# A change to a kernel

A Trainium2 kernel in raw Bass. Each change is traced through the code before it is run; then its result is given, and at the end why.

## The inputs

The reference program's inputs, by name, type and shape:

~~~text
x: float32 [6250, 256]
src: int32 [100000]
dst: int32 [100000]
L0_gnn_W_self: float32 [256, 256]
L0_gnn_W_neigh: float32 [256, 256]
L0_gnn_b: float32 [256]
L0_ffn_gamma: float32 [256]
L0_ffn_beta: float32 [256]
L0_ffn_Wr: float32 [256, 8]
L0_ffn_br: float32 [8]
L0_ffn_W1: float32 [8, 256, 512]
L0_ffn_b1: float32 [8, 512]
L0_ffn_W2: float32 [8, 512, 256]
L0_ffn_b2: float32 [8, 256]
~~~

## The kernel

This version passes the check below. Parts that the changes do not touch are left out, as marked.

~~~python
import math
from contextlib import ExitStack
import concourse.bass as bass
from concourse import mybir
P = 128
F32 = mybir.dt.float32
I32 = mybir.dt.int32
U32 = mybir.dt.uint32
ALU = mybir.AluOpType
ACT = mybir.ActivationFunctionType
AX = mybir.AxisListType
EPS = 1e-5
GT = 4
GS = 4
LC = 7
CHUNKS = (3, *[LC] * 6, 4)
AHEAD = 5
XF = 3
XP = 6
XR = 9
XW = 3
XY = 6
CONSTS = 16
EMPTY = 18
SHARE = 17 * P
RAW = 6
DENSE_BLOCKS = (0, 3, 6, 9, 18, 27, 47)
DENSE_GAP = (1.25, 2.3)
MERGE_CLAIMS = ((28, 12), (32, 16), (36, 20), (40, 24), (44, 28))
LAST_CLAIM = 40
MERGES_BESIDE = (3, 3, 3, 2, 2, 2, 2, 2)
TILES_BEHIND = 2
MERGE_BUFFERS = 15
MERGE_SEMS = 4
STAGE_BUFFERS = 3
FIRST_LIST = 8
LIST_STEP = 4
FINISH_GAP = (3.45, 3.18)
TILE_GAP = 1.75
BLOCK_STEPS = {"turn": (0, 0), "copy": (1, 0), "product": (2, 1), "x1": (3, 1), "root": (3, 1), "normal": (4, 2),
               "store": (4, 2), "second": (5, 2), "turn_normal": (5, 3), "copy_normal": (6, 3), "router": (7, 4),
               "choose": (8, 4), "shares": (8, 4), "place": (9, 5), "slots": (10, 5), "count": (11, 6), "list": (12, 6),
               "scatter": (13, 7)}
TILE_STEPS = {"turn": (0, 0), "copy": (1, 0), "hidden": (2, 1), "bias": (3, 1), "gelu": (3, 1), "result": (4, 2),
              "weigh": (5, 2), "store": (7, 4), "add": (9, 5)}
DENSE_STEPS = {"hidden": (0, 0), "bias": (1, 0), "gelu": (1, 0), "result": (2, 1), "sum": (3, 1)}
def plan(NB, NG, NE):
    done_at = []
    for n in range(NB - 1):
        g = int((NG * GT * P * math.sqrt((NB - 1 - n) / NB) - 1024) // (GT * P))
        done_at.append(NG - 1 - max(g, 0))
    done_at.append(NG - 1)
    late = NB - 5
    block_at = {step: [] for step in BLOCK_STEPS}
    for n in range(NB):
        if n == NB - 1:
            first = NG + 1
        else:
            first = max(done_at[n] + 2, AHEAD + math.ceil(FINISH_GAP[0] * min(n, FIRST_LIST + LIST_STEP) + FINISH_GAP[1] * max(n - FIRST_LIST - LIST_STEP, 0)), block_at["turn"][-1] + 3 if n else 0)
        if n >= late:
            first = max(first, *(block_at[step][-1] - at[1] for step, at in BLOCK_STEPS.items()))
            if n == late:
                first = max(first, block_at["choose"][-1] + 1 - BLOCK_STEPS["product"][1])
        for step, at in BLOCK_STEPS.items():
            block_at[step].append(first + at[n >= late])
    placed = [n + 1 - sum(d <= n for d in DENSE_BLOCKS) for n in range(NB)]
    lists = []
    for n in [*range(FIRST_LIST, NB - 8, LIST_STEP), NB - 7, NB - 5]:
        lists.append((n, 2 * placed[n] - (NE - 1)))
    lists.append((NB - 3, 2 * placed[NB - 3] + NE * (P - 1) // P))
    runs, tight, list_of = [], [], []
    at = 0.0
    for d, n in enumerate(DENSE_BLOCKS):
        for e in range(NE):
            at = max(at + DENSE_GAP[FIRST_LIST + LIST_STEP <= n < late], block_at["copy_normal"][n] + 1)
            runs.append((at, False, NE * d + e))
    at = 0.0
    for c, (n, upto) in enumerate(lists):
        ready = max(block_at["scatter"][n], block_at["list"][n]) + 2
        for j in range(len(tight), upto):
            tight.append(c >= len(lists) - 5)
            if tight[-1]:
                gap = 1.0 if len(tight) > 1 and tight[-2] else TILE_STEPS["bias"][0] + 1 - TILE_STEPS["hidden"][1]
            at = max(at + (gap if tight[-1] else TILE_GAP), ready)
            list_of.append(c)
            runs.append((at + TILE_STEPS["hidden"][tight[-1]], True, j))
    for i in range(TILES_BEHIND):
        runs[i - TILES_BEHIND] = (NG + i, True, len(tight) - TILES_BEHIND + i)
    order = []
    dense_at = {step: [] for step in DENSE_STEPS}
    tile_at = {step: [] for step in TILE_STEPS}
    slot = 0
    for at, is_tile, i in sorted(runs):
        slot = max(slot + 1, math.ceil(at))
        order.append((is_tile, i))
        if is_tile:
            for step, off in TILE_STEPS.items():
                tile_at[step].append(slot - TILE_STEPS["hidden"][tight[i]] + off[tight[i]])
        else:
            for step, off in DENSE_STEPS.items():
                dense_at[step].append(slot + off[DENSE_BLOCKS[i // NE] >= late])
    tile_at["add"] = [max(tile_at["add"][:j + 1]) for j in range(len(tight))]
    merges = []
    at = 0
    claimed = [(lists[[n for n, _ in lists].index(n)][1], upto) for n, upto in MERGE_CLAIMS]
    for tiles, upto in (*claimed, (lists[-1][1] - NE, LAST_CLAIM), (lists[-1][1], NB - 3)):
        at = max(at, tile_at["add"][tiles - 1] + 4)
        for m in range(len(merges) and merges[-1][0] + 1, upto + 1):
            if m not in DENSE_BLOCKS:
                merges.append((m, tiles, at if tiles < lists[-1][1] - NE and at < NG else None))
                at += 2
    return done_at, block_at, dense_at, lists, tile_at, list_of, order, merges
def build(nc, x, src, dst, w_self, w_neigh, b_gnn, gamma, beta, w_r, b_r, w1, b1, w2, b2, out):
    NP, D = x.shape
    NB = NP // P
    NT = src.shape[1]
    NG = NT // GT
    DK = D // P
    NE, _, H = w1.shape
    HK = H // P
    R = D + 1
    NJ_ALL = (2 * NP + NE * (P - 1)) // P
    CAP = 3 * SHARE
    FILLS = NE * SHARE // (2 * P)
    first_of = [sum(CHUNKS[:c]) for c in range(len(CHUNKS) + 1)]
    LC_N = len(CHUNKS)
    assert CAP >= NP + P and NE * SHARE % (2 * P) == 0
    assert first_of[-1] == NB and NG % GS == 0 and NJ_ALL <= P and DK == 2 and NE == 8
    done_at, block_at, dense_at, lists, tile_at, list_of, order, merges = plan(NB, NG, NE)
    NJ = len(list_of)
    EARLY = NE * len(DENSE_BLOCKS)
    UNITS = EARLY + NJ
    STAGE_MERGES = len([at for n, tiles, at in merges if at is not None])
    merge_buffer = [i % STAGE_BUFFERS if i < STAGE_MERGES else (i - STAGE_MERGES) % MERGE_BUFFERS for i in range(len(merges))]
    merge_use = [merge_buffer[:i].count(merge_buffer[i]) for i in range(len(merges))]
    unit_of_tile = [order.index((True, j)) for j in range(NJ)]
    unit_of_dense = [order.index((False, u)) for u in range(EARLY)]
    rank = [n - sum(d < n for d in DENSE_BLOCKS) for n in range(NB)]
    for d, n in enumerate(DENSE_BLOCKS):
        assert n + 2 >= NB or dense_at["sum"][NE * d] < block_at["choose"][n + 2]
        assert d < 1 or dense_at["hidden"][NE * d - 1] <= block_at["copy_normal"][n]
    for step, of_tile in (("hidden", "hidden"), ("bias", "bias"), ("gelu", "gelu"), ("result", "result"), ("sum", "weigh")):
        slots_of = [tile_at[of_tile][i] if is_tile else dense_at[step][i] for is_tile, i in order]
        assert all(slots_of[i] < slots_of[i + 1] or order[i][0] and order[i + 1][0] and slots_of[i] == slots_of[i + 1]
                   for i in range(UNITS - 1))
    DENSE = max(block_at["router"][NB - 1], tile_at["hidden"][-1] + 1)
    END = max(tile_at["add"][-1] + 1, DENSE + NE + 1)
    table = nc.dram_tensor("feature_table", [NP, D], F32, kind="Internal").ap()
    expert_out = nc.dram_tensor("expert_out", [NE * CAP + EMPTY * P, D], F32, kind="Internal").ap()
    rows_tab = nc.dram_tensor("expert_rows", [NE * CAP + EMPTY * P, R], F32, kind="Internal").ap()
    def load_values(engine, row, most, **check):
        return nc.values_load_multi_w_load_instructions(row, engines=[engine], min_val=0, max_val=most, **check)[1]
    unchecked = {"skip_runtime_bounds_check_because": "worked out on the chip from node numbers, within these bounds"}
    with ExitStack() as ctx:
        def sb(name, shape, dt=F32):
            return ctx.enter_context(nc.sbuf_tensor(name, shape, dt))
        def sem(name):
            return ctx.enter_context(nc.semaphore(name))
        bank = [ctx.enter_context(nc.psum_tensor(f"bank{i}", [P, 512], F32)) for i in range(8)]
        turned_b, hidden_b, result_b, sums_b, product_b, small_b = bank[2:8]
        heap = sb("heap", [P, NB * D])
        xs = heap[:, :].rearrange("p (b d) -> p b d", b=NB)
        w2_sb = heap[:, 0:HK * NE * D].rearrange("p (k e d) -> p k e d", k=HK, e=NE)
        behind = HK * NE * D
        w1_of = [heap[:, behind + s * DK * H:behind + (s + 1) * DK * H].rearrange("p (k h) -> p k h", k=DK) for s in range(XW)]
        behind += XW * DK * H
        hid = [heap[:, behind + s * H:behind + (s + 1) * H].rearrange("p (k t) -> p k t", k=HK) for s in range(2)]
        assert behind + 2 * H <= NB * D
        agg = sb("agg", [P, NB + 1, D + 1])
        ring = sb("ring", [P, GS * GT, D + 1])
        onehot = sb("onehot", [P, GS, GT, P])
        onehot_flat = onehot[:, :, :, :].rearrange("p a b c -> p (a b c)")
        sums_again = onehot_flat[:, GT * P:GT * P + D]
        ws_sb = sb("ws_sb", [P, DK, D])
        wn_sb = sb("wn_sb", [P, DK, D])
        bg_sb = sb("bg_sb", [P, D])
        wr_sb = sb("wr_sb", [P, DK, NE])
        br_sb = sb("br_sb", [P, NE])
        gb_sb = sb("gb_sb", [P, 2, DK])
        b1_sb = sb("b1_sb", [P, NE, HK])
        b2_sb = sb("b2_sb", [P, NE, D])
        ident = sb("ident", [P, P])
        upper = sb("upper", [P, P])
        ones = sb("ones", [P, P])
        iota = sb("iota", [P, P])
        iota_p = sb("iota_p", [P, 1])
        slots_of = sb("slots_of", [P, NB, 2], I32)
        slot_1 = sb("slot_1", [P, 2], I32)
        slot_2 = sb("slot_2", [P, 2], I32)
        caps = sb("caps", [P, NE + 1])
        rows_128 = sb("rows_128", [1, P])
        half = sb("half", [P, 2])
        signs = sb("signs", [P, 2])
        eps_1 = sb("eps_1", [P, 1])
        eps_2 = sb("eps_2", [P, 1])
        empty_row = sb("empty_row", [P, R])
        src_sb = sb("src_sb", [P, NT], I32)
        dst_i = sb("dst_i", [P, NT], I32)
        inside = sb("inside", [P, NT])
        target = sb("target", [P, NT])
        idx = sb("idx", [P, 1], I32)
        base_i = sb("base_i", [P, NG], I32)
        block_i = sb("block_i", [1, NG], I32)
        in_first = sb("in_first", [P, NG])
        base_f = in_first[0:1, :]
        in_second = sb("in_second", [P, NG])
        n_missed = sb("n_missed", [P, 2])
        missed_i = sb("missed_i", [1, 1], I32)
        fine = sb("fine", [1, 2])
        claim = sb("claim", [1, NB - 1])
        stats = sb("stats", [P, NB, 6])
        mv = sb("mv", [P, NB, 2])
        rstd = sb("rstd", [P, NB])
        nmr = sb("nmr", [P, NB])
        xf = [sb(f"xf{s}", [P, D]) for s in range(XF)]
        ff = [sb(f"ff{s}", [P, D]) for s in range(XF)]
        rows = [sb(f"rows{s}", [P, 2, R]) for s in range(XP)]
        sums_t = [sb(f"sums_t{s}", [P, 2 * DK, P]) for s in range(2)]
        normal_t = [sb(f"normal_t{s}", [P, DK, P]) for s in range(2)]
        ninv = [sb(f"ninv{s}", [P, 1]) for s in range(2)]
        nstats = [sb(f"nstats{s}", [P, 6]) for s in range(2)]
        nmv = [sb(f"nmv{s}", [P, 2]) for s in range(2)]
        nscale = [sb(f"nscale{s}", [P, 1]) for s in range(2)]
        logits = [sb(f"logits{s}", [P, NE]) for s in range(2)]
        top = [sb(f"top{s}", [P, NE]) for s in range(2)]
        top_i = [sb(f"top_i{s}", [P, NE], U32) for s in range(2)]
# ... lines 227 to 265 left out
        small_in, dst_in, src_in, w2_in = (sem(n) for n in ("small_in", "dst_in", "src_in", "w2_in"))
        x_in = [sem(f"x_in{c}") for c in range(LC_N)]
        consts, agg_zero, ring_ones = (sem(n) for n in ("consts", "agg_zero", "ring_ones"))
        var_ready, root_ready, stats_ready, feat_ready = (sem(n) for n in ("var_ready", "root_ready", "stats_ready", "feat_ready"))
# ... lines 270 to 282 left out
                def one(n):
                    return sem(f"{name}_{n}")
                def ring_of(n, depth):
                    return [sem(f"{name}_{n}{s}") for s in range(depth if planned else 1)]
# ... lines 287 to 326 left out
            def nth(self, n):
                return rank[n] if self.planned else n
            def unit(self, j):
                return unit_of_tile[j] if self.planned else j
            def slot(self, n, depth):
                return n % depth if self.planned else 0
            def use(self, n, depth):
                return n // depth + 1 if self.planned else n + 1
            def freed(self, n, depth):
                return max(n - depth + 1, 0) if self.planned else n
# ... lines 337 to 342 left out
        LAST = NB - 1
        block = ctx.enter_context(nc.Block())
        def group_row(t, i):
            if GS <= t < RAW:
                return rows[2 * (t - GS) + i // 2][:, i % 2, :]
            return ring[:, (t if t < GS else t - RAW + GS) % GS * GT + i, :]
        def nodes(t, b):
            return t[bass.ds(b * P, P), :]
        def blocks_in(t, step, ahead=0):
            return [n for n in range(NB) if block_at[step][n] - ahead == t]
        def routed_in(t, step):
            return [n for n in blocks_in(t, step) if n < LAST and n not in DENSE_BLOCKS]
        def tiles_in(t, step, ahead=0):
            return [j for j in range(NJ) if tile_at[step][j] - ahead == t]
        def early_in(t, step, ahead=0):
            return [u for u in range(EARLY) if dense_at[step][u] - ahead == t]
        def merges_in(t, ahead=0):
            return [i for i in range(STAGE_MERGES) if merges[i][2] - ahead == t]
        def merges_beside(e):
            return range(STAGE_MERGES + sum(MERGES_BESIDE[:e]), min(STAGE_MERGES + sum(MERGES_BESIDE[:e + 1]), len(merges)))
        def tiles_put(hold, S, count):
            if S.planned:
                for k in range(2):
                    hold(S.y_put[k], 16 * ((count + 1 - k) // 2))
            else:
                hold(S.y_put[0], 16 * count)
        def x1_of(S, n):
            return agg[:, NB - 1 - n, 0:D] if S.planned else agg[:, bass.ds(n, 1), 0:D].rearrange("p o d -> p (o d)")
        def slots_at(S, n):
            return slots_of[:, NB - 1 - n, :] if S.planned else slot_1[:, :]
        def dense_in(t):
            return [e for e in range(NE) if DENSE + e == t]
        list_at = {n: c for c, (n, upto_n) in enumerate(lists)}
        @block.sync
        def _(sp):
            def hold(s, v):
                if isinstance(v, int) and v == 0:
                    return
                sp.wait_ge(s, v)
                if not isinstance(v, int):
                    sp.sem_inc(gate_sp, 1)
            sp.dma_start(dst_i[:, :], dst).then_inc(dst_in, 16)
            x_v, table_v = (t.rearrange("(b p) d -> p b d", p=P) for t in (x, table))
            sp.dma_start(src_sb[:, :], src).then_inc(src_in, 16)
            for c in range(0, LC_N, 2):
                s = slice(first_of[c], first_of[c + 1])
                sp.dma_start(xs[:, s, :], x_v[:, s, :]).then_inc(x_in[c], 16)
            for c in range(LC_N):
                s = slice(first_of[c], first_of[c + 1])
                sp.wait_ge(feat_ready, first_of[c + 1])
# ... lines 393 to 401 left out
            sp.dma_start(out[NP:NP + P, :], empty_row[:, 0:D]).then_inc(trash_out, 16)
            sp.wait_ge(table_out, 16 * LC_N)
            def load_nodes(S, n, b):
                s = S.slot(n, XF)
                hold(S.x1_set, S.freed(n, XF))
                sp.dma_start(xf[s][:, :], nodes(x, b)).then_inc(S.node_in[s], 16)
                sp.dma_start(ff[s][:, :], nodes(table, b)).then_inc(S.node_in[s], 16)
            def store_merged(i):
                k = merge_buffer[i]
                sp.wait_ge(merged, i + 1)
                sp.dma_start(nodes(out, NB - 1 - merges[i][0]), merge_b[k][:, 0:D]).then_inc(x_in[k] if k < STAGE_BUFFERS else d_out, 16)
            def all_placed(S, n):
                if S.planned:
                    for m in range(max(rank[n] - XP + 1, 0), rank[n] + 1):
                        sp.wait_ge(S.scattered[m % XP], 32 * (m // XP + 1))
                else:
                    sp.wait_ge(S.scattered[0], 32 * (n + 1))
            def close_lists(S, n_lists):
                sp.wait_ge(S.listed, n_lists)
                for e0 in range(0, NE, 4):
                    ends = load_values(mybir.EngineType.SP, end_i[0:1, e0:e0 + 4], NE * CAP - P, **unchecked)
                    for end in ends:
                        sp.dma_start(rows_tab[bass.ds(end, P), :], empty_row[:, :]).then_inc(S.ends_out, 16)
                sp.wait_ge(S.ends_out, 16 * NE)
            def load_early_w1(u):
                w = unit_of_dense[u] % XW
                hold(main.hidden, main.freed(unit_of_dense[u], XW))
                for k in range(DK):
                    sp.dma_start(w1_of[w][:, k, :], w1[u % NE, k * P:(k + 1) * P, :]).then_inc(main.w1_in[w], 16)
            def store_dense(d):
                sp.wait_ge(d_sum, 2 * NE * (d + 1))
                sp.dma_start(nodes(out, NB - 1 - DENSE_BLOCKS[d]), x1_of(main, DENSE_BLOCKS[d])).then_inc(d_out, 16)
            def load_rows(S, j):
                s = S.slot(j, XR)
                hold(S.y_set, S.freed(j, XR))
                at, = load_values(mybir.EngineType.SP, list_i[0:1, bass.ds(j, 1), 1], NE * CAP + (EMPTY - 1) * P, **unchecked)
                sp.dma_start(row[s][:, :], rows_tab[bass.ds(at, P), :]).then_inc(S.row_in[s], 16)
            def load_w1_of(S, j):
                w = S.slot(S.unit(j), XW)
                hold(S.hidden, S.freed(S.unit(j), XW))
                e, = load_values(mybir.EngineType.SP, list_i[0:1, bass.ds(j, 1), 0], NE - 1, **unchecked)
                for k in range(DK):
                    sp.dma_start(w1_of[w][:, k, :], w1[bass.ds(e, 1), k * P:(k + 1) * P, :].rearrange("o p h -> p (o h)")).then_inc(S.w1_in[w], 16)
            def store_rows(S, j):
                if S.planned:
                    tiles_put(hold, S, max(j - 1, 0))
                else:
                    hold(S.y_put[0], 16 * j)
                hold(S.y_set, j + 1)
                if S.planned and j == 0:
                    sp.wait_ge(trash_out, 16 * (FILLS + EMPTY + 1))
                at, = load_values(mybir.EngineType.SP, list_i[0:1, bass.ds(j, 1), 1], NE * CAP + (EMPTY - 1) * P, **unchecked)
                sp.dma_start(expert_out[bass.ds(at, P), :], y_out[S.slot(j, XY)][:, :]).then_inc(S.y_put[S.slot(j, 2)], 16)
            load_nodes(main, 0, NB - 1)
            seen = -1
            for t in range(END):
                if t in range(1, 2 * HK, 2):
                    k = t // 2
                    sp.wait_ge(summed, t)
                    sp.dma_start(w2_sb[:, k, :, :], w2[:, k * P:(k + 1) * P, :].rearrange("e p d -> p e d")).then_inc(w2_in, 16)
                if t == 2 * HK + 1:
                    sp.wait_ge(summed, t)
                    sp.dma_start(b1_sb[:, :, :], b1).then_inc(w2_in, 16)
                    sp.dma_start(b2_sb[:, :, :], b2.broadcast_to([P, NE * D]).rearrange("p (e d) -> p e d", e=NE)).then_inc(w2_in, 16)
                if 2 * HK + 2 <= t < 2 * HK + 2 + EMPTY:
                    i = t - (2 * HK + 2)
                    sp.dma_start(rows_tab[NE * SHARE + i * P:NE * SHARE + (i + 1) * P, :], empty_row[:, :]).then_inc(trash_out, 16)
                for i in range(FILLS):
                    if t == 2 * HK + 2 + i // 2:
                        two = expert_out[2 * P * i:2 * P * (i + 1), :].rearrange("(p c) d -> p c d", c=2)
                        sp.dma_start(two, empty_row[:, 0:D].unsqueeze(1).broadcast_to([P, 2, D])).then_inc(trash_out, 16)
                for j in tiles_in(t, "store"):
                    store_rows(main, j)
                for i in merges_in(t, -1):
                    store_merged(i)
                for n in blocks_in(t, "turn", 2):
                    if n:
                        load_nodes(main, n, NB - 1 - n)
                for u in early_in(t, "hidden", 2):
                    load_early_w1(u)
                for u in early_in(t, "sum", -1):
                    if u % NE == NE - 1 and DENSE_BLOCKS[u // NE] < LAST - 1:
                        store_dense(u // NE)
                for j in tiles_in(t, "hidden", 2):
                    load_w1_of(main, j)
                for j in tiles_in(t, "turn", 2):
                    c = list_of[j]
                    if c > seen:
                        if c == len(lists) - 1:
                            sp.wait_ge(trash_out, 16 * (FILLS + EMPTY + 1))
                        all_placed(main, lists[c][0])
                        if c == len(lists) - 1:
                            close_lists(main, c + 1)
                        sp.wait_ge(main.listed, c + 1)
                        seen = c
                    load_rows(main, j)
            if DENSE_BLOCKS[-1] == LAST - 1:
                sp.wait_ge(added, NG)
                store_dense(len(DENSE_BLOCKS) - 1)
            for i in range(STAGE_MERGES, len(merges)):
                store_merged(i)
            sp.wait_ge(d_sum, 2 * (EARLY + NE))
            sp.dma_start(nodes(out, 0), agg[:, 0, 0:D]).then_inc(d_out, 16)
            for k in range(STAGE_BUFFERS):
                sp.wait_ge(x_in[k], 16 * (merge_buffer.count(k) + 1))
            sp.wait_ge(d_out, 16 * (len(DENSE_BLOCKS) + 1 + len([k for k in merge_buffer if k >= STAGE_BUFFERS])))
            sp.wait_ge(miss_ready, 1)
            n_miss = sp.value_load(missed_i[0:1, 0:1], min_val=0, max_val=2 * NT * P)
            with sp.If(n_miss > 0):
                sp.dma_start(dst_i[:, :], dst).then_inc(dst_in, 16)
                sp.wait_ge(edges_done, 1)
                for i in range(EMPTY):
                    sp.dma_start(rows_tab[NE * CAP + i * P:NE * CAP + (i + 1) * P, :], empty_row[:, :]).then_inc(trash_out, 16)
                load_nodes(again, 0, 0)
                with sp.Fori(1, NB) as n:
                    load_nodes(again, n, n)
                all_placed(again, NB - 1)
                close_lists(again, 1)
                sp.wait_ge(trash_out, 16 * (FILLS + 2 * EMPTY + 1))
                load_rows(again, 0)
                load_w1_of(again, 0)
                store_rows(again, 0)
                with sp.Fori(1, NJ_ALL) as j:
                    load_rows(again, j)
                    load_w1_of(again, j)
                    store_rows(again, j)
                def merge_again(n):
                    hold(merged, n + (len(merges) + 1))
                    sp.dma_start(nodes(out, n), again_b[:, 0:D]).then_inc(edges_done, 16)
                    hold(edges_done, n * 16 + 17)
                merge_again(0)
                with sp.Fori(1, NB) as n:
                    merge_again(n)
        @block.gpsimd
        def _(pool):
            def hold(s, v):
                if isinstance(v, int) and v == 0:
                    return
                pool.wait_ge(s, v)
                if not isinstance(v, int):
                    pool.sem_inc(gate_pool, 1)
            precise = {"allow_small_or_imprecise_dtypes": True}
            pool.memset(ones[:, :], 1.0).then_inc(consts, 1)
            pool.iota(iota[:, :], [[1, P]], base=0, channel_multiplier=0, **precise).then_inc(consts, 1)
            pool.iota(iota_p[:, :], [[0, 1]], base=0, channel_multiplier=1, **precise).then_inc(consts, 1)
            pool.iota(caps[:, :], [[SHARE, NE + 1]], base=0, channel_multiplier=0, **precise).then_inc(consts, 1)
            pool.iota(rows_128[:, :], [[P, P]], base=0, channel_multiplier=0, **precise).then_inc(consts, 1)
            pool.memset(half[:, :], 0.5).then_inc(consts, 1)
            pool.memset(signs[:, 0:1], 0.5).then_inc(consts, 1)
            pool.memset(signs[:, 1:2], -0.5).then_inc(consts, 1)
            pool.memset(eps_1[:, :], EPS).then_inc(consts, 1)
            pool.memset(eps_2[:, :], EPS * EPS).then_inc(consts, 1)
            pool.memset(empty_row[:, :], 0.0).then_inc(consts, 1)
            pool.memset(placed_so_far[:, :], 0.0).then_inc(consts, 1)
            pool.memset(handed[:, :], 0.0).then_inc(consts, 1)
            pool.memset(upto[:, :], 0.0).then_inc(consts, 1)
            pool.wait_ge(consts, 1)
            pool.affine_select(out=ident[:, :], in_=ones[:, :], compare_op=ALU.is_equal, fill=0.0,
                               base=0, pattern=[[-1, P]], channel_multiplier=1).then_inc(consts, 1)
            pool.affine_select(out=upper[:, :], in_=ones[:, :], compare_op=ALU.is_gt, fill=0.0,
                               base=0, pattern=[[1, P]], channel_multiplier=-1).then_inc(consts, 1)
            pool.memset(ring[:, :, D:D + 1], 1.0).then_inc(ring_ones, 1)
            for s in range(2 * (RAW - GS)):
                pool.memset(rows[s][:, :, D:D + 1], 1.0).then_inc(ring_ones, 1)
            def clear(lo, hi):
                for b in range(lo, hi):
                    pool.memset(agg[:, b, :], 0.0).then_inc(agg_zero, 1)
            def gather(t):
                g, q = NG - 1 - t, t % GS
                if t >= RAW:
                    pool.wait_ge(summed, (t - GS if t - GS >= RAW else t - RAW) + 1)
                if t >= GS:
                    pool.wait_ge(gathered[q], 16 * GT * (t // GS))
                for i in range(GT):
                    k = g * GT + i
                    pool.indirect_dma_start(group_row(t, i)[:, 0:D], None, x if t < RAW else table,
                                            bass.IndirectOffsetOnAxis(src_sb[:, k:k + 1], 0)).then_inc(gathered[q], 16)
            def scatter_rows(S, n):
                s = S.slot(S.nth(n), XP)
                hold(S.second, S.nth(n) + 1)
                hold(S.rows_set, S.nth(n) + 1)
                for c in range(2):
                    pool.indirect_dma_start(rows_tab, bass.IndirectOffsetOnAxis(slots_at(S, n)[:, c:c + 1], 0),
                                            rows[s][:, c, :], None).then_inc(S.scattered[s], 16)
            def take_rows(i):
                n, tiles, at = merges[i]
                k = merge_buffer[i]
                if k >= STAGE_BUFFERS:
                    pool.wait_ge(summed, NG)
                else:
                    pool.wait_ge(x_in[k], 16 * (merge_use[i] + 1))
                pool.wait_ge(taken[i % MERGE_SEMS], 32 * (i // MERGE_SEMS))
                tiles_put(hold, main, tiles)
                for c in range(2):
                    pool.indirect_dma_start(merge_b[k][:, c * D:(c + 1) * D], None, expert_out[0:NE * SHARE, :],
                                            bass.IndirectOffsetOnAxis(slots_at(main, n)[:, c:c + 1], 0)).then_inc(taken[i % MERGE_SEMS], 16)
            cleared = NB + 1 - (LC_N - 2) * LC
            clear(0, cleared)
            pool.wait_ge(src_in, 16)
            pool.wait_ge(ring_ones, 1 + 2 * (RAW - GS))
            for c in range(LC_N - 2):
                if c < RAW:
                    gather(c)
                pool.wait_ge(stats_ready, c + 2)
                clear(cleared + c * LC, cleared + (c + 1) * LC)
            pool.wait_ge(table_out, 16 * LC_N)
            for t in range(END):
                if RAW <= t < NG:
                    gather(t)
                for n in routed_in(t, "scatter"):
                    scatter_rows(main, n)
                for i in merges_in(t):
                    take_rows(i)
            for i in range(STAGE_MERGES, len(merges)):
                take_rows(i)
            pool.wait_ge(miss_ready, 1)
            n_miss = pool.value_load(missed_i[0:1, 0:1], min_val=0, max_val=2 * NT * P)
            with pool.If(n_miss > 0):
                pool.wait_ge(dst_in, 32)
                pool.memset(ring[:, 0, D:D + 1], 1.0).then_inc(ring_ones, 1)
                with pool.Fori(0, NT) as t:
                    pool.wait_ge(m_sum, NB * t + 1)
                    pool.tensor_copy(idx[:, 0:1], src_sb[:, bass.ds(t, 1)]).then_inc(m_idx, 1)
                    pool.wait_ge(m_idx, t + 1)
                    pool.sem_inc(gate_pool, 1)
                    pool.indirect_dma_start(ring[:, 0, 0:D], None, table,
                                            bass.IndirectOffsetOnAxis(idx[:, 0:1], 0)).then_inc(m_gathered, 16)
                scatter_rows(again, 0)
                with pool.Fori(1, NB) as n:
                    scatter_rows(again, n)
                pool.wait_ge(again.y_put[0], 16 * NJ_ALL)
                def take_again(n):
                    hold(edges_done, n * 16 + 1)
                    pool.tensor_copy(slot_2[:, :], slots_of[:, bass.ds(NB - 1 - n, 1), :].rearrange("p o c -> p (o c)")).then_inc(m_idx, 1)
                    hold(m_idx, n + (NT + 1))
                    for c in range(2):
                        pool.indirect_dma_start(again_b[:, c * D:(c + 1) * D], None, expert_out,
                                                bass.IndirectOffsetOnAxis(slot_2[:, c:c + 1], 0)).then_inc(m_gathered, 16)
                take_again(0)
                with pool.Fori(1, NB) as n:
                    take_again(n)
        @block.scalar
        def _(act):
            def hold(s, v):
                if isinstance(v, int) and v == 0:
                    return
                act.wait_ge(s, v)
                if not isinstance(v, int):
                    act.sem_inc(gate_act, 1)
            x_v = x.rearrange("(b p) d -> p b d", p=P)
            for c in range(1, LC_N, 2):
                s = slice(first_of[c], first_of[c + 1])
                act.dma_start(xs[:, s, :], x_v[:, s, :]).then_inc(x_in[c], 16)
            act.wait_ge(consts, CONSTS)
            def root_of(c):
                lo, hi = first_of[c], first_of[c + 1]
                act.wait_ge(var_ready, c + 1)
                act.activation(rstd[:, lo:hi], mv[:, lo:hi, 1], ACT.Sqrt, bias=eps_1[:, 0:1]).then_inc(root_ready, 1)
            def raw_root_of(t):
                lo, hi = t * GT, (t + 1) * GT
                act.wait_ge(var_ready, LC_N + t + 1)
                act.activation(rstd[:, lo:hi], mv[:, lo:hi, 1], ACT.Sqrt, bias=eps_1[:, 0:1]).then_inc(root_ready, 1)
            def raw_normal(t):
                act.wait_ge(stats_ready, LC_N + t + 1)
                for i in range(t * GT, (t + 1) * GT):
                    r = group_row(t, i - t * GT)[:, 0:D]
                    last = act.activation(r, r, ACT.Identity, bias=nmr[:, i:i + 1], scale=rstd[:, i:i + 1])
                last.then_inc(feat_ready, 1)
            root_of(0)
            for c in range(LC_N):
                lo, hi = first_of[c], first_of[c + 1]
                act.wait_ge(stats_ready, c + 1)
                for b in range(lo, hi):
                    act.activation(xs[:, b, :], xs[:, b, :], ACT.Identity, bias=nmr[:, b:b + 1],
                                   scale=rstd[:, b:b + 1]).then_inc(feat_ready, 1)
                    if b == (lo + hi) // 2 and c + 1 < LC_N:
                        root_of(c + 1)
                if c == LC_N - 2:
                    raw_root_of(0)
                    raw_root_of(1)
            raw_normal(0)
            raw_normal(1)
            raw_root_of(2)
            raw_root_of(3)
            raw_normal(2)
            raw_normal(3)
            for t in range(4, RAW):
                raw_root_of(t)
                raw_normal(t)
            def copy_sums(S, n):
                hold(S.produced, S.freed(n, 2))
                hold(S.sums_turned, n + 1)
                act.copy(sums_t[S.slot(n, 2)][:, :, :], sums_b[:, :].rearrange("p (k t) -> p k t", k=2 * DK)).then_inc(S.sums_copied, 1)
            def root(S, n):
                s = S.slot(n, 2)
                hold(S.moments, n + 1)
                act.activation(nscale[s][:, :], nmv[s][:, 1:2], ACT.Sqrt, bias=eps_2[:, 0:1], scale=1.0 + EPS).then_inc(S.root, 1)
            def second_row(S, n):
                s = S.slot(S.nth(n), XP)
                hold(S.normal, n + 1)
                act.copy(rows[s][:, 1, 0:D], rows[s][:, 0, 0:D]).then_inc(S.second, 1)
            def copy_normal(S, n):
                hold(S.routed, S.freed(n, 2))
                hold(S.normal_turned, n + 1)
                if S.planned and n == 0:
                    act.wait_ge(small_in, 16 * 7)
                to = normal_t[S.slot(n, 2)]
                if S.planned and n in DENSE_BLOCKS:
                    to = dense_t
                    d = DENSE_BLOCKS.index(n)
                    hold(S.hidden, unit_of_dense[NE * d - 1] + 1 if d else 0)
                for k in range(DK):
                    last = act.activation(to[:, k, :], sums_b[:, k * P:(k + 1) * P], ACT.Identity,
                                          bias=gb_sb[:, 1, k:k + 1], scale=gb_sb[:, 0, k:k + 1])
                last.then_inc(S.normal_copied, 1)
            def shares(S, n):
                s = S.slot(n, 2)
                hold(S.lead_set, n + 1)
                act.activation(share[s][:, :], lead[s][:, :], ACT.Tanh, scale=0.5).then_inc(S.shared, 1)
            def copy_row(S, j):
                s = S.slot(j, 2)
                if not S.planned or j >= 2:
                    hold(S.hidden, unit_of_tile[j - 2] + 1 if S.planned else j)
                hold(S.row_turned, j + 1)
                for k in range(DK):
                    last = act.activation(row_t[s][:, k, :], turned_b[:, k * P:(k + 1) * P], ACT.Identity,
                                          bias=gb_sb[:, 1, k:k + 1], scale=gb_sb[:, 0, k:k + 1])
                last.then_inc(S.row_copied, 1)
            def gelu(S, u):
                s = S.slot(u, 2)
                hold(S.biased, u + 1)
                act.activation(hid[s], hid[s], ACT.Gelu).then_inc(S.gelu, 1)
            def load_w1(e):
                w = (UNITS + e) % XW
                for k in range(DK):
                    act.dma_start(w1_of[w][:, k, :], w1[e, k * P:(k + 1) * P, :]).then_inc(main.w1_in[w], 16)
            def w1_behind(u):
                if u >= UNITS - XW:
                    act.wait_ge(main.hidden, u + 1)
                    load_w1(u + XW - UNITS)
            def dense_gelu(e):
                act.wait_ge(d_biased, e + 1)
                act.activation(hid[e % 2], hid[e % 2], ACT.Gelu).then_inc(d_gelu, 1)
                if e + XW < NE:
                    act.wait_ge(d_hidden, e + 1)
                    load_w1(e + XW)
            for t in range(END):
                for n in blocks_in(t, "copy"):
                    copy_sums(main, n)
                for n in blocks_in(t, "copy_normal"):
                    if n < NB - 5:
                        copy_normal(main, n)
                for j in tiles_in(t, "copy"):
                    copy_row(main, j)
                for u in early_in(t, "gelu"):
                    gelu(main, unit_of_dense[u])
                    w1_behind(unit_of_dense[u])
                for j in tiles_in(t, "gelu"):
                    gelu(main, main.unit(j))
                    w1_behind(main.unit(j))
                for n in blocks_in(t, "copy_normal"):
                    if n >= NB - 5:
                        copy_normal(main, n)
                for n in blocks_in(t, "shares"):
                    shares(main, n)
                for e in dense_in(t):
                    dense_gelu(e)
                for n in blocks_in(t, "root"):
                    root(main, n)
                for n in routed_in(t, "second"):
                    second_row(main, n)
            act.wait_ge(miss_ready, 1)
            n_miss = act.value_load(missed_i[0:1, 0:1], min_val=0, max_val=2 * NT * P)
            with act.If(n_miss > 0):
                act.wait_ge(edges_done, 1)
                def finish_again(n):
                    copy_sums(again, n)
                    root(again, n)
                    second_row(again, n)
                    copy_normal(again, n)
                    shares(again, n)
                def tile_again(j):
                    copy_row(again, j)
                    gelu(again, j)
                finish_again(0)
                with act.Fori(1, NB) as n:
                    finish_again(n)
                tile_again(0)
                with act.Fori(1, NJ_ALL) as j:
                    tile_again(j)
        @block.tensor
        def _(pe):
            def hold(s, v):
                if isinstance(v, int) and v == 0:
                    return
                pe.wait_ge(s, v)
                if not isinstance(v, int):
                    pe.sem_inc(gate_pe, 1)
            pe.sem_inc(m_sum, 1)
            pe.wait_ge(consts, CONSTS)
            pe.wait_ge(base_ready, 1)
            pe.matmul(product_b[:, 0:NG], ones[0:1, :], base_f, start=True, stop=True).then_inc(base_bc, 1)
            pe.wait_ge(ring_ones, 1 + 2 * (RAW - GS))
            def turn(to, rows_of):
                for k in range(DK):
                    last = pe.transpose(to[:, k * P:(k + 1) * P], rows_of[:, k * P:(k + 1) * P], ident[:, :])
                return last
            def group(t):
                q = t % GS
                pe.wait_ge(hot_ready, t + 1)
                if t < RAW:
                    pe.wait_ge(feat_ready, NB + t + 1)
                pe.wait_ge(gathered[q], 16 * GT * (t // GS + 1))
# ... lines 815 to 847 left out
            def turn_normal(S, n):
                hold(S.normal, n + 1)
                hold(S.sums_copied, issued["sums"] if S.planned else n + 1)
                issued["normal"] += 1
                turn(sums_b, rows[S.slot(S.nth(n), XP)][:, 0, :]).then_inc(S.normal_turned, 1)
            def router(S, n):
                hold(S.normal_copied, n + 1)
                hold(S.x1_set, issued["product"] if S.planned else n + 1)
                issued["router"] += 1
                t = dense_t if S.planned and n in DENSE_BLOCKS else normal_t[S.slot(n, 2)]
                for k in range(DK):
                    last = pe.matmul(product_b[:, 0:NE], t[:, k, :], wr_sb[:, k, :],
                                     start=(k == 0), stop=(k == DK - 1))
                last.then_inc(S.routed, 1)
            def place(S, n):
                hold(S.chosen, n + 1)
                hold(S.acc_set, S.freed(S.nth(n), 1))
                if S.planned:
                    hold(S.c_list, max(20 * issued["count"] - 19, 0))
                pe.matmul(small_b[:, D + 16:D + 16 + NE], upper[:, :], both[S.slot(n, 2)][:, :], start=True, stop=False)
                pe.matmul(small_b[:, D + 16:D + 16 + NE], ones[:, :], placed_so_far[:, :], start=False, stop=True).then_inc(S.placed, 1)
            def count(S, c, n):
                pe.wait_ge(S.acc_set, S.nth(n) + 1)
                if c:
                    pe.wait_ge(S.listed, c)
                issued["count"] += 1
                pe.matmul(small_b[0:1, D + 32:D + 32 + NE], ones[:, 0:1], placed_so_far[:, :], start=True, stop=True).then_inc(S.counted, 1)
            def turn_row(S, j):
                hold(S.row_in[S.slot(j, XR)], 16 * S.use(j, XR))
                hold(S.row_copied, S.freed(j, 1))
                turn(turned_b, row[S.slot(j, XR)]).then_inc(S.row_turned, 1)
            def hidden(S, u, turned):
                w = S.slot(u, XW)
                hold(S.w1_in[w], 16 * DK * S.use(u, XW))
                hold(S.biased, S.freed(u, 1))
                for c in range(HK):
                    for k in range(DK):
                        last = pe.matmul(hidden_b[:, c * P:(c + 1) * P], w1_of[w][:, k, c * P:(c + 1) * P],
                                         turned[:, k, :], start=(k == 0), stop=(k == DK - 1))
                last.then_inc(S.hidden, 1)
            def hidden_of_rows(S, j):
                hold(S.row_copied, j + 1)
                hidden(S, S.unit(j), row_t[S.slot(j, 2)])
            def result_free(i):
                if i:
                    is_tile, k = order[i - 1]
                    if is_tile:
                        pe.wait_ge(main.c_y, k + 1)
                    else:
                        pe.wait_ge(d_sum, 2 * (k + 1))
# ... lines 898 to 909 left out
            def early_result(u):
                hold(main.gelu, unit_of_dense[u] + 1)
                result_free(unit_of_dense[u])
                for k in range(HK):
                    last = pe.matmul(result_b[:, 0:D], hid[unit_of_dense[u] % 2][:, k, :], w2_sb[:, k, u % NE, :],
                                     start=(k == 0), stop=(k == HK - 1))
                last.then_inc(main.result, 1)
# ... lines 917 to 930 left out
            def dense_result(e):
                pe.wait_ge(d_gelu, e + 1)
                if e == 0:
                    result_free(UNITS)
                if e >= 2:
                    pe.wait_ge(d_sum, 2 * (EARLY + e - 1))
                for k in range(HK):
                    last = pe.matmul(dense_result_b[e % 2][:, 0:D], hid[e % 2][:, k, :], w2_sb[:, k, e, :],
                                     start=(k == 0), stop=(k == HK - 1))
                last.then_inc(d_result, 1)
# ... lines 941 to 981 left out
            with pe.If(n_miss > 0):
                pe.wait_ge(ring_ones, 2 + 2 * (RAW - GS))
                with pe.Fori(0, NT) as t:
                    pe.wait_ge(m_gathered, 16 * (t + 1))
# ... lines 986 to 992 left out
                def finish_again(n):
                    turn_sums(again, n, n)
                    product(again, n)
                    turn_normal(again, n)
                    router(again, n)
                    place(again, n)
                def tile_again(j):
                    turn_row(again, j)
                    hidden_of_rows(again, j)
                    results(again, j)
# ... lines 1003 to 1011 left out
        def _(dve):
            def hold(s, v):
                if isinstance(v, int) and v == 0:
                    return
                dve.wait_ge(s, v)
                if not isinstance(v, int):
                    dve.sem_inc(gate_dve, 1)
            links = [0]
            def link(ins):
                links[0] += 1
                ins.then_inc(chain, 1)
                dve.wait_ge(chain, links[0])
            def linker(s, first, count):
                done = [0]
                def after(ins):
                    done[0] += 1
                    assert done[0] <= count
                    ins.then_inc(s, 1)
                    hold(s, first + done[0])
                return after
# ... lines 1032 to 1034 left out
            def moments_of(c):
                lo, hi = first_of[c], first_of[c + 1]
                dve.wait_ge(x_in[c], 16)
                for b in range(lo, hi):
                    last = dve.bn_stats(stats[:, b, :], xs[:, b, :])
                link(last)
                for b in range(lo, hi):
                    last = dve.bn_aggr(mv[:, b, :], stats[:, b, :])
                last.then_inc(var_ready, 1)
            def raw_moments(t):
                lo, hi = t * GT, (t + 1) * GT
                dve.wait_ge(feat_ready, hi)
                dve.wait_ge(gathered[t % GS], 16 * GT * (t // GS + 1))
                for i in range(lo, hi):
                    last = dve.bn_stats(stats[:, i, :], group_row(t, i - lo)[:, 0:D])
                link(last)
                for i in range(lo, hi):
                    last = dve.bn_aggr(mv[:, i, :], stats[:, i, :])
                last.then_inc(var_ready, 1)
            moments_of(0)
            for c in range(LC_N):
                lo, hi = first_of[c], first_of[c + 1]
                if c + 1 < LC_N:
                    moments_of(c + 1)
                else:
# ... lines 1060 to 1065 left out
            def raw_scales(t):
                lo, hi = t * GT, (t + 1) * GT
                dve.wait_ge(root_ready, LC_N + t + 1)
                link(dve.reciprocal(rstd[:, lo:hi], rstd[:, lo:hi]))
                dve.scalar_tensor_tensor(out=nmr[:, lo:hi], in0=mv[:, lo:hi, 0], scalar=-1.0, in1=rstd[:, lo:hi],
                                         op0=ALU.mult, op1=ALU.mult).then_inc(stats_ready, 1)
            def one_hots(t):
                g, q = NG - 1 - t, t % GS
                if t >= GS:
                    dve.wait_ge(summed, t - GS + 1)
                dve.tensor_tensor(onehot[:, q, :, :], iota[:, :].unsqueeze(1).broadcast_to([P, GT, P]),
                                  target[:, g * GT:(g + 1) * GT].unsqueeze(2).broadcast_to([P, GT, P]),
                                  ALU.is_equal).then_inc(hot_ready, 1)
# ... lines 1079 to 1115 left out
            def add_sums(t, blk):
                g = NG - 1 - t
                dve.wait_ge(summed, t + 1)
                if t:
                    dve.wait_ge(added, t)
                for n, mask in ((0, in_first), (1, in_second)):
                    a = agg[:, bass.ds(blk + n, 1), :].rearrange("p o d -> p (o d)")
                    last = dve.scalar_tensor_tensor(out=a, in0=bank[t % 2][:, 0:D + 1], scalar=mask[:, g:g + 1],
                                                    in1=a, op0=ALU.mult, op1=ALU.add)
                last.then_inc(added, 1)
# ... lines 1126 to 1150 left out
            def normal(S, n):
# ... lines 1152 to 1157 left out
                if S.planned and n == 0:
                    dve.wait_ge(summed, RAW)
                if S.planned and n - 1 in DENSE_BLOCKS:
                    hold(S.normal_turned, n)
# ... lines 1162 to 1236 left out
            def merge_claim(k):
                link(dve.scalar_tensor_tensor(out=fresh[:, :], in0=handed[:, :], scalar=float(P), in1=snap[:, k, :],
                                              op0=ALU.mult, op1=ALU.is_lt))
                link(dve.tensor_reduce(late[:, k:k + 1], fresh[:, :], AX.X, ALU.add))
            def share_claim():
                k = len(MERGE_CLAIMS)
                link(dve.tensor_scalar(fresh[:, :], small_b[0:1, D + 32:D + 32 + NE], float(SHARE - P), None, ALU.is_gt))
                link(dve.tensor_reduce(late[:, k:k + 1], fresh[:, :], AX.X, ALU.add))
                link(dve.scalar_tensor_tensor(out=fresh[:, :], in0=first_pass[:, :], scalar=float(P), in1=snap[:, k, :],
                                              op0=ALU.mult, op1=ALU.is_lt))
                dve.tensor_scalar(late[:, k + 2:k + 3], rest_upto[:, 0:1], float(lists[-1][1] - lists[-2][1] - NE), None, ALU.is_gt)
                link(dve.tensor_reduce(late[:, k + 1:k + 2], fresh[:, :], AX.X, ALU.add))
                link(dve.tensor_reduce(late[:, k + 3:k + 4], late[:, 0:k + 3], AX.X, ALU.add))
                dve.tensor_tensor(missed_i[:, :], late[:, k + 3:k + 4], n_missed[0:1, 1:2], ALU.add).then_inc(miss_ready, 1)
            def add_rows(i):
                k = merge_buffer[i]
                m = merge_b[k]
                after = linker(halved, i, 1)
                dve.wait_ge(taken[i % MERGE_SEMS], 32 * (i // MERGE_SEMS + 1))
                after(dve.tensor_tensor(m[:, 0:D], m[:, 0:D], m[:, D:2 * D], ALU.add))
                dve.tensor_tensor(m[:, 0:D], m[:, 0:D], x1_of(main, merges[i][0]), ALU.add).then_inc(merged, 1)
            def expert(j):
                return load_values(mybir.EngineType.DVE, list_i[0:1, bass.ds(j, 1), 0], NE - 1, **unchecked)[0]
            def hidden_bias(S, u, e):
                hold(S.result, S.freed(u, 2))
                hold(S.hidden, u + 1)
                dve.tensor_tensor(hid[S.slot(u, 2)], hidden_b[:, :].rearrange("p (k t) -> p k t", k=HK),
                                  b1_sb[:, bass.ds(e, 1), :].rearrange("p o k -> p (o k)").unsqueeze(2).broadcast_to([P, HK, P]),
                                  ALU.add).then_inc(S.biased, 1)
            def weighted(S, j, e):
                y = y_out[S.slot(j, XY)]
                after = linker(S.c_y, j, 1)
                tiles_put(hold, S, S.freed(j, XY))
                hold(S.result, S.unit(j) + 1)
                after(dve.tensor_tensor(y[:, :], result_b[:, 0:D], b2_sb[:, bass.ds(e, 1), :].rearrange("p o d -> p (o d)"),
                                        ALU.add))
                dve.tensor_scalar(y[:, :], y[:, :], row[S.slot(j, XR)][:, D:D + 1], None, ALU.mult).then_inc(S.y_set, 1)
# ... lines 1274 to 1294 left out
            def dense_bias(e):
                if e == 0:
                    dve.wait_ge(main.result, UNITS)
                if e >= 2:
                    dve.wait_ge(d_result, e - 1)
                dve.wait_ge(d_hidden, e + 1)
                dve.tensor_tensor(hid[e % 2], dense_hidden_b[e % 2][:, :].rearrange("p (k t) -> p k t", k=HK),
                                  b1_sb[:, e, :].unsqueeze(2).broadcast_to([P, HK, P]), ALU.add).then_inc(d_biased, 1)
            def dense_sum(e):
                y = x1_of(main, LAST)
                dve.wait_ge(d_sum, 2 * (EARLY + e))
                dve.scalar_tensor_tensor(out=y, in0=b2_sb[:, e, :], scalar=spread[1][:, e:e + 1], in1=y,
                                         op0=ALU.mult, op1=ALU.add).then_inc(d_sum, 1)
                dve.wait_ge(d_sum, 2 * (EARLY + e) + 1)
                dve.wait_ge(d_result, e + 1)
                dve.scalar_tensor_tensor(out=y, in0=dense_result_b[e % 2][:, 0:D], scalar=spread[1][:, e:e + 1], in1=y,
                                         op0=ALU.mult, op1=ALU.add).then_inc(d_sum, 1)
            def group_sums(t):
                hold(main.sums_turned, len([n for n in range(LAST) if block_at["turn"][n] <= t]))
                beside = [u for u in range(EARLY) if DENSE_BLOCKS[u // NE] == LAST - 1 and dense_at["sum"][u] <= t]
                if beside:
                    dve.wait_ge(d_sum, 2 * (beside[-1] + 1))
                add_sums(t - 1, window_of.pop(t - 1))
            of_tile, window_of = {}, {}
            for t in range(END):
                if t == NG:
                    group_sums(t)
                if t < NG:
                    if t % GS == 0:
                        g = NG - 1 - t
                        windows = load_values(mybir.EngineType.DVE, block_i[0:1, g - GS + 1:g + 1], NB - 1, **unchecked)
                        for i in range(GS):
                            window_of[t + i] = windows[GS - 1 - i]
                    if t + 2 < RAW:
                        raw_moments(t + 2)
                    if t + 2 < NG:
                        one_hots(t + 2)
                    if t + 2 < RAW:
                        raw_scales(t + 2)
                if t == 3:
# ... lines 1335 to 1412 left out
                def finish_again(n):
                    degrees(again, n, n)
                    x1_sums(again, n)
                    normal(again, n)
                    choose(again, n)
                    slots(again, n, n)
                def tile_again(j):
                    e = expert(j)
                    hidden_bias(again, j, e)
                    weighted(again, j, e)
# ... lines 1423 to 1430 left out
                def merge_again(n):
                    hold(m_gathered, n * 32 + (16 * NT + 32))
                    dve.tensor_tensor(again_b[:, 0:D], again_b[:, 0:D], again_b[:, D:2 * D], ALU.add).then_inc(halved, 1)
                    hold(halved, n + (len(merges) + 1))
                    dve.tensor_tensor(again_b[:, 0:D], again_b[:, 0:D], x1_of(again, n), ALU.add).then_inc(merged, 1)
# ... lines 1436 to 1438 left out
def kernel(x, src, dst, L0_gnn_W_self, L0_gnn_W_neigh, L0_gnn_b, L0_ffn_gamma, L0_ffn_beta, L0_ffn_Wr, L0_ffn_br,
# ... lines 1440 to 1447 left out
    def columns(a, fill):
        whole = np.full(e_pad, fill, a.dtype)
        whole[:len(a)] = a
        return np.ascontiguousarray(whole.reshape(-1, P).T)
# ... lines 1452 to 1462 left out
    for name, a in arrays.items():
        a = np.ascontiguousarray(a)
        feeds[f"in_{name}"] = a
        args[name] = nc.dram_tensor(f"in_{name}", a.shape, mybir.dt.from_np(a.dtype), kind="ExternalInput").ap()
    out = nc.dram_tensor("out", (n_pad + P, d), F32, kind="ExternalOutput").ap()
# ... lines 1468 to 1471 left out
~~~

## The check

Each version is built for the chip and then run in the instruction-level simulator with its race detector on. The run must end, and the outputs must be finite and agree with the reference within bounds. A version can fail by a data race, a semaphore race, a deadlock, NaN or inf, wrong values, a read of memory that it has not written, or a refusal by the build. The simulator fills memory that was never written with NaN and refuses most reads of bytes that still belong to an earlier tile.

## Change 1, to the kernel above

~~~diff
--- before.py
+++ after.py
@@ -23,7 +23,7 @@
 CONSTS = 16
 EMPTY = 18
 SHARE = 17 * P
-RAW = 6
+RAW = 7
 DENSE_BLOCKS = (0, 3, 6, 9, 18, 27, 47)
 DENSE_GAP = (1.25, 2.3)
 MERGE_CLAIMS = ((28, 12), (32, 16), (36, 20), (40, 24), (44, 28))
~~~

### Trace

1. The diff has one hunk. `RAW = 6` becomes `RAW = 7`. The constant feeds:
   - `group_row` (`ring` or `rows` as the destination of a group);
   - the `ring_ones` memsets and waits;
   - `gather` and both loops that call it;
   - the scalar loop `range(4, RAW)`;
   - the vector calls of `raw_moments` and `raw_scales`;
   - the tensor condition `if t < RAW`;
   - `dve.wait_ge(summed, RAW)` in `normal`.

   Semaphores touched are `gathered`, `summed`, `var_ready`, `root_ready`, `stats_ready`, `feat_ready` and `ring_ones`.

2. Does the index into `rows` stay in range? For `GS <= t < RAW` the row is `rows[2 * (t - GS) + i // 2]`. Group 6 gives `rows[4]` and `rows[5]`. `XP = 6` and `rows = [... for s in range(XP)]` supply indices 0 to 5, so it fits exactly.

3. Are the ones columns counted consistently? `for s in range(2 * (RAW - GS))` now makes 6 memsets, plus one for `ring`, giving 7. Pool and PE wait for `1 + 2 * (RAW - GS)` = 7. The rare branch waits for `2 + 2 * (RAW - GS)` = 8, after one more memset. These agree.

4. Does the ring rotation hold? Group 7 takes slot (7-7+4)%4 = 0, last used by group 0; since 7-4 = 3 < 7, the wait is `summed` >= 0+1 = 1. Group 8 takes slot 1 and waits for 2. Group 10 takes slot 3 and waits for 4, matching group 3. Group 11 takes slot 0 again, its 11-4 = 7 is not below 7, and it waits for 8, which covers group 7. The reuse arithmetic is right in itself.

5. Is every group gathered? The pool prologue reads `for c in range(LC_N - 2): if c < RAW: gather(c)`. `CHUNKS = (3, *[LC] * 6, 4)` has 8 entries, so `LC_N` = 8 and c runs 0 to 5. Calls made are `gather(0)` through `gather(5)`. The main loop has `if RAW <= t < NG: gather(t)`, whose first call is `gather(7)`. With the old value, prologue 0..5 and main loop from 6 met exactly. Now `gather(6)` is in neither, and no other printed pool line calls `gather`.

6. Who waits for group 6? The vector loop at t = 4 has `if t + 2 < RAW: raw_moments(t + 2)`, that is `raw_moments(6)`. It executes `dve.wait_ge(feat_ready, hi)` with hi = 28, satisfiable by the 49 block normalisations. It then executes `dve.wait_ge(gathered[t % GS], 16 * GT * (t // GS + 1))`, which is `gathered[2]` >= 16·4·2 = 128.

7. What does `gathered[2]` reach? `gather(2)` adds 4·16 = 64. The next group with t%4 = 2 that is actually called is 10. Before its DMAs, `gather(10)` runs `if t >= GS: pool.wait_ge(gathered[q], 16 * GT * (t // GS))`, so it needs `gathered[2]` >= 64·2 = 128. The value is 64, and only this blocked stream could raise it. Pool stops there at the latest, and DVE stops in `raw_moments(6)` or earlier.

8. Could another engine release them? The printed increments of `gathered` are only in `gather`. The scalar prologue now includes t = 6: `raw_root_of(6)` waits for `var_ready` >= 8+6+1 = 15. Vector supplies 8 from chunks and 6 from groups 0 to 5, which is 14, and the fifteenth follows the blocked wait. The scalar engine stays before its main loop. PE `group(6)` needs `feat_ready` >= 49+7 = 56, while raw groups give 55, and it also needs `gathered[2]` >= 128. The rest of `group` is left out and cannot undo those printed waits.

9. Does an unordered access come first? `gather(7)` writes ring slot 0 after `summed` >= 1; `gather(8)` and `gather(9)` follow `summed` >= 2 and 3. Their same-semaphore predecessors 3, 4 and 5 are complete by the `gathered` waits of 64, 128 and 128. The table reads follow `pool.wait_ge(table_out, 16 * LC_N)`. Group 6's rows would be read only behind the 128 wait, so no unwritten data is consumed. `stats` and `mv` entries 24 to 27 are likewise touched only behind it.

10. Does the build object? The printed assertions do not use `RAW`, and `plan` does not take it. No tensor grows. The left-out parts of `group`, `normal` and `kernel` are not guessed at.

11. Weighing: the missing `gather(6)` is certain on every schedule. The forecast is that vector waits for `gathered[2]` = 128 with the count at 64, scalar and tensor wait behind it, and pool cannot pass `gather(10)`. The run is expected to hang before any wrong value is produced.

Verdict before the run: it deadlocks (chance of passing: 2 in 100).

### Result

The version deadlocked.

~~~text
DeadlockException: Deadlock detected!
simulate(): machine quiescent with 40 timeline(s) still parked — deadlock:
  core 0 I-17845: parked on SemWait { wait: SyncWait { sync_type: semaphore, id: 129, ant_name: Some("gathered2"), wait_mode: sem_ge_imm, wait_value: Some(128), wait_reg: None }, receive_overhead_ns: 7 }
  core 0 I-4186: parked on SemWait { wait: SyncWait { sync_type: semaphore, id: 129, ant_name: Some("gathered2"), wait_mode: sem_ge_imm, wait_value: Some(128), wait_reg: None }, receive_overhead_ns: 8 }
  core 0 I-7758: parked on SemWait { wait: SyncWait { sync_type: semaphore, id: 115, ant_name: Some("var_ready"), wait_mode: sem_ge_imm, wait_value: Some(15), wait_reg: None }, receive_overhead_ns: 8 }
[cut]
~~~

## Trying a fix

Step 5 of the trace found this fault: `gather(6)` has no caller, so `gathered2` stays at 64 below the awaited 128, and the `var_ready` wait for 15 follows (steps 6 to 8). The pool prologue must issue it; the printed message is cut.

~~~diff
--- before.py
+++ after.py
@@ -605,4 +605,6 @@
                 pool.wait_ge(stats_ready, c + 2)
                 clear(cleared + c * LC, cleared + (c + 1) * LC)
+            for c in range(LC_N - 2, RAW):
+                gather(c)
             pool.wait_ge(table_out, 16 * LC_N)
             for t in range(END):
~~~

The added loop calls `gather(6)` once, after `gather(2)` is counted at 64 and before `gather(7)`, so `gathered[2]` reaches 128 and `gather(10)` passes. It fills `rows[4]` and `rows[5]`, whose ones are counted and whose reuse likely follows the wait for `summed` at 7 in `normal`. It reads `x`, so it needs no `table_out`. The remaining risk is a left-out line that assumes six raw groups, or a cycle through the later `normal` wait; both seem small. Chance of passing: 86 in 100.

The patched version passed the check.

The pass confirms that `gather(6)` was the missing piece in the simulator; the patched version was not run on a chip. The patch cures the fault and gives up nothing of `RAW = 7`. "The pool prologue must issue it" is too strong: by the printed lines the main loop could issue it too, if its condition began at `min(RAW, LC_N - 2)`; that form was not run. The reuse of `rows[4]` and `rows[5]` was judged partly from left-out lines of `normal`.

## Why change 1 failed

A wait for a count above every reachable one never ends; that rule comes from the code and the message. Before the change `LC_N - 2` and `RAW` were both 6, so the prologue's range ended where the main loop's began and every group was gathered once. A chip would hang too, since the Trainium skill's page on debugging hangs lists unsatisfiable semaphore waits as a cause. Chip run: not run.

The trace in hindsight. The forecast was right. Step 5 decided it by running both pool loops to their ends, and steps 6 and 7 recount correctly.

Step 9 is false where it says "`stats` and `mv` entries 24 to 27 are likewise touched only behind it". `moments_of` writes entries 24 to 30 earlier, for the chunk starting at block 24. The verdict does not depend on this.

The count of 14 in step 8 assumes calls `raw_moments(0)` and `raw_moments(1)` in left-out lines; the parked wait for 15 supports it. Its account of `group` names printed waits but leaves out `hot_ready`, which `one_hots(6)` would also fail to raise.

Step 1 lists `dve.wait_ge(summed, RAW)`, but no later step tests it. The patched version's pass answers that for the simulator.

To carry over. When a constant moves the boundary between a prologue loop and a main loop, check that the two ranges still cover every index once, above all where the prologue is also bounded by another constant that had the same value.
